# A change to a kernel

A Trainium2 kernel in raw Bass. Each change is traced through the code before it is run; then its result is given, and at the end why.

## The inputs

From the reference program:

~~~python
kernel_name = 'mk_recurrent_d1_jaxref_r4_18acc3'
_drawn_inputs = setup_inputs
def setup_inputs(seed: int=0):
    np.random.seed(seed)
    _w = jnp.asarray
    def _L0_attn_setup():
        import jax, jax.numpy as jnp
        import numpy as np
        B, T, V, D = (4, 512, 512, 128)
        key = jax.random.key(seed)
        ks = jax.random.split(key, 8)
        x = jax.random.normal(ks[0], (B, T, V), dtype=jnp.float32)
        Wq = 0.02 * jax.random.normal(ks[1], (V, D), dtype=jnp.float32)
        Wk = 0.02 * jax.random.normal(ks[2], (3, V, D), dtype=jnp.float32)
        Wv = 0.02 * jax.random.normal(ks[3], (3, V, D), dtype=jnp.float32)
        Wo = 0.02 * jax.random.normal(ks[4], (D, V), dtype=jnp.float32)
        Wg = 0.02 * jax.random.normal(ks[5], (V, 3), dtype=jnp.float32)
        decay_logits = jnp.array([0.0, 3.0, 5.0], dtype=jnp.float32)
        out_scale = jnp.float32(0.1)
        return {'x': x, 'Wq': Wq, 'Wk': Wk, 'Wv': Wv, 'Wo': Wo, 'Wg': Wg, 'decay_logits': decay_logits, 'out_scale': out_scale}
    _L0_attn_in = _L0_attn_setup()
    def _L0_ffn_setup():
        import jax, jax.numpy as jnp
        import numpy as np
        HIDDEN = 512
        INTER = 1376
        LUT_SIZE = 16
        def _ghost_linear(x, idx, lut):
            w = lut[idx]
            return jnp.einsum('bsh,oh->bso', x, w)
        key = jax.random.key(seed)
        k_x, k_lut, k_g, k_u, k_d = jax.random.split(key, 5)
        x = jax.random.normal(k_x, (2, 1024, HIDDEN), dtype=jnp.float32)
        lut = jax.random.normal(k_lut, (LUT_SIZE,), dtype=jnp.float32) * 0.02
        gate_idx = jax.random.randint(k_g, (INTER, HIDDEN), 0, LUT_SIZE, dtype=jnp.int32)
        up_idx = jax.random.randint(k_u, (INTER, HIDDEN), 0, LUT_SIZE, dtype=jnp.int32)
        down_idx = jax.random.randint(k_d, (HIDDEN, INTER), 0, LUT_SIZE, dtype=jnp.int32)
        return {'x': x, 'lut': lut, 'gate_idx': gate_idx, 'up_idx': up_idx, 'down_idx': down_idx}
    _L0_ffn_in = _L0_ffn_setup()
    _d = {'L0_attn_x': _L0_attn_in['x'], 'L0_attn_Wq': _L0_attn_in['Wq'], 'L0_attn_Wk': _L0_attn_in['Wk'], 'L0_attn_Wv': _L0_attn_in['Wv'], 'L0_attn_Wo': _L0_attn_in['Wo'], 'L0_attn_Wg': _L0_attn_in['Wg'], 'L0_attn_decay_logits': _L0_attn_in['decay_logits'], 'L0_attn_out_scale': _L0_attn_in['out_scale'], 'L0_ffn_lut': _L0_ffn_in['lut'], 'L0_ffn_gate_idx': _L0_ffn_in['gate_idx'], 'L0_ffn_up_idx': _L0_ffn_in['up_idx'], 'L0_ffn_down_idx': _L0_ffn_in['down_idx']}
    _x0 = _d['L0_attn_x']
    _d['L0_attn_x'] = jax.random.normal(jax.random.fold_in(jax.random.key(seed), 1), (8, 1024, 512), dtype=_x0.dtype)
    del _x0
    return _d
def setup_inputs(seed=0):
    import zlib
    import numpy as np
    out = dict(_drawn_inputs(seed))
    spreads = {}
    factors = {}
    for name, (base, spread) in spreads.items():
        noise = np.random.default_rng([zlib.crc32(name.encode()), seed]).standard_normal(out[name].shape)
        drawn = base * np.exp(spread * noise) if base else spread * noise
        out[name] = jnp.asarray(drawn.astype(out[name].dtype))
    for name, factor in factors.items():
        out[name] = (out[name] * factor).astype(out[name].dtype)
    return out
~~~

## The kernel

This version passes the check below. Parts that the changes do not touch are left out, as marked.

~~~python
from contextlib import ExitStack
import concourse.bass as bass
from concourse import mybir
ALU = mybir.AluOpType
ACT = mybir.ActivationFunctionType
AX = mybir.AxisListType
F32 = mybir.dt.float32
F16 = mybir.dt.float16
I32 = mybir.dt.int32
P = 128
BANK = 512
GT = 4
GRP = GT * P
# ... lines 14 to 20 left out
QP = -14
SP = -16
HP = -(7 + 2 * WP + XP)
def attention_ffn_kernel(nc, x, idx, lut, wq, wk, wv, wo, wg, decay_logits, out_scale, out):
    NTOK, V = x.shape
    D = wq.shape[1]
    NH = wk.shape[0]
    KC = V // P
    F = 1376
    FC = -(-F // P)
    FM = [min(P, F - m * P) for m in range(FC)]
    T = 1024
# ... lines 33 to 38 left out
    HALF = GRP // 2
    HV = V // 2
    NSET = -(-FC // 2)
    NP = 7
    NPG = NSET * NP
    MS = [[m for m in (2 * s, 2 * s + 1) if m < FC] for s in range(NSET)]
    MW = [P * len(ms) for ms in MS]
# ... lines 46 to 55 stand in the diff
    NSLOT = -(-ND // 2)
    NSEQ = NPG + NE * NSLOT
    RING = 2 * NP
    assert FC == 2 * ND + 1 and GPB * NSEQ % RING == 0
# ... lines 60 to 69 stand in the diff
    NDIR = 5
    UNITS = [("down", b) for b in range(whole, whole + NDIR)]
    SETS = [5, 2, 3, 4, 1, 0]
# ... lines 73 to 81 left out
    NU = len(UNITS)
# ... lines 83 to 104 left out
    PIECES, MIDDLE = {}, {}
# ... lines 106 to 120 left out
    for k, (bank, chain, other) in CHAIN.items():
# ... lines 122 to 131 left out
    LATE = 3
    ORDERED = [piece for u in range(NU + LATE) for piece in MIDDLE.get(u, []) + PIECES.get(u, [])]
# ... lines 134 to 141 left out
    before = {}
    for n, (s, op, part) in enumerate(ORDERED):
        BUSY[s, op, part] = before.get(bank_of(s, op), 0)
        before[bank_of(s, op)] = n + 1
# ... lines 146 to 175 left out
    with ExitStack() as ctx:
        def sb(name, shape, dt):
            return ctx.enter_context(nc.sbuf_tensor(name, shape, dt))
        def ps(name, dt=F32):
            return ctx.enter_context(nc.psum_tensor(name, [P, BANK], dt))
# ... lines 181 to 188 stand in the diff
        x_next = sb("x_next", [P, GT, V], F32)
        x_out = sb("x_out", [P, GT, V], F32)
        xp = sb("xp", [P, 2, V], F32)
        xhat_half = sb("xhat_half", [P, GT, 2, V], F16)
        xt = sb("xt", [P, 2, 2 * KC, GRP], F16)
# ... lines 194 to 196 left out
        chalf = sb("chalf", [P, 2, 2, 4 * HV], F16)
# ... lines 198 to 224 left out
        fade_v = sb("fade_v", [P, NH], F32)
        nhalf = sb("nhalf", [P, GT], F32)
        WO, LUT = 4, 5
# ... lines 228 to 245 left out
        logit = sb("logit", [P, GT, NH], F32)
# ... lines 247 to 263 left out
        eye4 = mask[:, 0].rearrange("p (q c) -> p q c", q=CG)
        HB = 2 * ND * NE * HALF * 2
# ... lines 266 to 277 stand in the diff
            return at[k].bitcast(F16).rearrange("p (s j c) -> p s j c", s=2, **dims)
        h = at["h"].bitcast(F16).rearrange("p (a s e t) -> p a s e t", a=2, s=ND, e=NE)
        qk_hi, qk_lo = (halves("qk", j=1 + NH)[:, s] for s in range(2))
        v_hi, v_lo = (halves("v", j=GT)[:, s] for s in range(2))
        vb_hi, vb_lo = (halves("vb", j=GT)[:, s] for s in range(2))
        ht = at["vb"].bitcast(F16)[:, HD:HD + 2 * GRP].rearrange("p (a t) -> p a t", a=2)
        cb = at["cb"].rearrange("p (b m t) -> p b m t", b=6, m=2)
        XC, YC, ZC, SC = (cb[:, 0], cb[:, 1]), cb[:, 2], cb[:, 3], (cb[:, 4], cb[:, 5])
        C11, P5, C12, C22, C21 = cb[:, 0], cb[:, 2], cb[:, 3], cb[:, 4], cb[:, 1]
# ... lines 287 to 310 stand in the diff
                 xhat_half[:, :, :, :].rearrange("p t a (b c) -> p (t a) b c", b=2)]
        a21 = tt[:, 0:2].rearrange("p c v -> p (c v)").bitcast(F16).rearrange("p (s c) -> p s c", s=2)
        n_ix = CG * BANK // 2
        spare = x_out[:, :, :].rearrange("p t v -> p (t v)")
        codes = [spare[:, n:n + n_ix].bitcast(F16).rearrange("p (q c) -> p q c", q=CG) for n in (0, n_ix)]
        for half in (xt[:, 1].rearrange("p k t -> p (k t)"), chalf[:, :, :, :].rearrange("p a s v -> p (a s v)")):
            codes += [half[:, n:n + CG * BANK].rearrange("p (q c) -> p q c", q=CG) for n in (0, CG * BANK)]
# ... lines 318 to 324 stand in the diff
        s_xn = sem("next_x_in")
        s_xo = sem("x_to_add_in")
# ... lines 327 to 343 left out
        s_scale = sem("scales_ready")
# ... lines 345 to 349 left out
        s_ahi = sem("a_hi_ready")
        s_alo = sem("a_lo_ready")
# ... lines 352 to 355 left out
        s_sum = sem("sum_stored")
        s_wr = [[sem(f"block_written{par}_{p}") for p in range(NP)] for par in range(2)]
        s_dwr = [sem(f"down_blocks_written{k}") for k in range(ND)]
# ... lines 359 to 364 left out
        s_xhi = sem("xhat_hi_ready")
        s_xlo = sem("xhat_lo_ready")
        s_xt = [sem(f"xt_in{t}") for t in range(GT)]
# ... lines 368 to 373 left out
        s_qkl = sem("qk_lo_ready")
        s_pv = sem("v_in_psum")
        s_v = sem("v_hi_ready")
        s_vl = sem("v_lo_ready")
        s_lg = sem("logits_ready")
        s_vb = sem("vb_ready")
        s_vbh = sem("vb_hi_ready")
        s_vbl = sem("vb_lo_ready")
# ... lines 382 to 385 left out
        s_pr = sem("probs_ready")
# ... lines 387 to 389 left out
        s_mix = sem("gated_ready")
# ... lines 391 to 393 left out
        s_st = sem("state_ready")
        s_bl = [sem(f"blend_in{t}") for t in range(GT)]
        s_go = sem("transposes_let_go")
        s_pp = sem("product_in_psum")
        s_e1 = sem("first_copied")
        s_u2 = sem("u2_ready")
        s_u4 = sem("u4_ready")
        s_c22 = sem("c22_ready")
        s_c12 = sem("c12_ready")
        s_c21 = sem("c21_ready")
        s_sg1 = sem("silu1_ready")
# ... lines 405 to 417 left out
        s_ca = sem("down_block_added")
        s_z = sem("attn_ready")
        s_pso = sem("attn_in_psum")
        s_g = sem("g_ready")
        s_y1 = sem("product_ready")
        s_yr = sem("y_ready")
        x_v = x.rearrange("(n t p) v -> n p t v", t=GT, p=P)
        out_v = out.rearrange("(n t p) v -> n p t v", t=GT, p=P)
        f_up = scale_up[:, :].bitcast(F32)
        f_down = scale_down[:, :].bitcast(F32)
# ... lines 428 to 433 left out
        UPDATE = {9: 0, 18: 1, 30: 2}
        ROWS1 = {16: 0, 27: 1}
# ... lines 436 to 442 stand in the diff
        NMIX = 2 * NH
        NRS = 8
        NTT = 4
        NHS = 4
        MATS = [0, 1, 2, 3, WO]
        SQUARE_AT = {17: 0, 18: 1, 19: 2, 20: 3, 21: WO}
        HIGH_AT = {25: 0, 26: 1, 27: 2, 28: 3, 29: WO}
        LOW_AT = {29: 0, 30: 1, 31: 2, 32: 3, 33: WO}
        SCALES_AT = 26
# ... lines 452 to 466 stand in the diff
            return i * GPB + (GPB - 1 - g)
        def width(s):
# ... lines 469 to 482 left out
        block = ctx.enter_context(nc.Block())
        @block.sync
        def _(sp):
# ... lines 486 to 510 left out
            def transpose(dst, src, done):
                sp.sem_inc(s_go, 1)
                sp.dma_start_transpose(dst, src).then_inc(done, 16)
# ... lines 514 to 520 stand in the diff
                    sp.wait_ge(s_cast_down[u[1] - whole - NDIR], 16)
                elif u[0] == "ends":
# ... lines 523 to 627 left out
        def _(pool):
# ... lines 629 to 694 left out
            def heads(ap):
                return ap.rearrange("p (h c) -> p h c", h=NH)
            def group(i, g, last, ahead):
                gi = i * GPB + g
                def low1(s):
                    pool.wait_ge(s_hh1, gi * NSET + s + 1)
                    if s == ND:
                        M = FM[FC - 1]
# ... lines 703 to 706 left out
                def low2(s):
                    pool.wait_ge(s_hh2, gi * NSET + s + 1)
                    if s == ND:
                        M = FM[FC - 1]
# ... lines 711 to 718 left out
                def h_sums2(s):
                    c0 = (gi * ND + s) * NHS
# ... lines 721 to 730 left out
                def fade(n):
# ... lines 732 to 734 left out
                    pool.wait_ge(s_st, gi * GT + n + 1)
                    G_.tensor_tensor(heads(faded[:, :]), heads(state[:, :]),
                                     fade_tile[:, :].unsqueeze(2).broadcast_to([P, NH, P]), ALU.mult).then_inc(s_fade, 1)
                def finish(n):
                    block, t0, v0 = ((C11, 2, 0), (C12, 2, HV), (C22, 0, HV), (C21, 0, 0))[n]
                    to = x_out[:, t0:t0 + 2, v0:v0 + HV]
                    if n == 0:
                        pool.wait_ge(s_xo, 16 * GT * (gi + 1))
# ... lines 743 to 749 stand in the diff
                def x_sums(pair):
                    c0 = (gi * 2 + 2 + pair) * NTT
                    b11, b21 = xp[:, 0, 0:HV], xp[:, 0, HV:V]
                    b12, b22 = xp[:, 1, 0:HV], xp[:, 1, HV:V]
                    pool.wait_ge(s_xh, gi * GT + GT + 2 * pair + 2)
                    G_.tensor_tensor(tt[:, T1], b12, b11, ALU.subtract).then_inc(s_tt, 1)
                    G_.tensor_tensor(tt[:, T3], b22, b12, ALU.subtract).then_inc(s_tt, 1)
                    pool.wait_ge(s_tt, c0 + 1)
# ... lines 758 to 804 left out
        def _(act):
            act.sem_inc(s_g, FREE)
            act.sem_inc(s_z, FREE)
            def copy(dst, src, **kw):
# ... lines 809 to 817 stand in the diff
                if n == WO:
# ... lines 819 to 831 left out
            def store(b):
# ... lines 833 to 840 left out
                else:
# ... lines 842 to 844 left out
                    for n, op in enumerate(ops):
                        if op == A21:
                            if s != SETS[0]:
                                prev = SETS[SETS.index(s) - 1]
# ... lines 849 to 852 left out
            def store_sum(s, op, part):
                act.wait_ge(s_psum, NTH[s, op, part] + 1)
                bank = B[bank_of(s, op)]
# ... lines 856 to 867 left out
                elif s not in SETS:
                    copy(held(s, op, part), bank[:, 0:HV]).then_inc(s_sum, 1)
                else:
                    if part == 0 and EARLY[s]:
                        act.wait_ge(s_wr[s % 2][op], 16 * EARLY[s])
                    copy(held(s, op, part), bank[:, 0:width(s)]).then_inc(s_sum, 1)
            for b in range(NU + LATE):
                for piece in MIDDLE.get(b, ()):
                    store_sum(*piece)
# ... lines 877 to 883 stand in the diff
                    square(SQUARE_AT[b])
                if b in HIGH_AT:
# ... lines 886 to 891 stand in the diff
                gi = i * GPB + g
                if g == 0:
                    copy(warm[:, :], dlog[:, 0:1])
                def x_sums_high(pair):
                    act.wait_ge(s_tt, (gi * 2 + 3 + pair) * NTT)
# ... lines 897 to 902 stand in the diff
                    act.wait_ge(s_pp, made(gi, s, 0))
                    if s == QK:
                        if gi:
# ... lines 906 to 915 stand in the diff
                def qk_high(n):
                    done = ((s_c22, of_set(gi, QK) + 1), (s_pp, made(gi, QK, 4)), (s_c12, of_set(gi, QK) + 1),
                            (s_c21, of_set(gi, QK) + 1))[n]
                    block, j0, t0 = QKB[n]
                    act.wait_ge(*done)
                    if n == 0:
                        act.wait_ge(s_y1, gi * GT + GT)
                    if j0 == 0:
                        copy(q32[:, t0:t0 + HALF], block[:, 0], scale=2.0 ** QP).then_inc(s_q32, 1)
                    copy(qk_hi[:, j0:j0 + 2, t0:t0 + HALF], block, scale=2.0 ** QP).then_inc(s_qk, 1)
# ... lines 926 to 947 stand in the diff
                    q, (M, w) = gi * NSET + s, shape(s)
                    act.wait_ge(s_c12, of_set(gi, s) + 1)
                    nc.scalar.activation(YB[s][0:M, 0:w], YB[s][0:M, 0:w], ACT.Silu,
                                         scale=f_down[0:M, LUT:LUT + 1]).then_inc(s_sg2, 1)
                def high1(s):
                    act.wait_ge(s_h1, gi * NSET + s + 1)
                    if s == ND:
                        M = FM[FC - 1]
# ... lines 956 to 958 left out
                def high2(s):
                    act.wait_ge(s_h2, gi * NSET + s + 1)
                    if s == ND:
                        M = FM[FC - 1]
# ... lines 963 to 996 left out
                def partial(n):
                    to, bank, e = ((C11, 1, E11), (P5, 2, ET1), (C12, 1, EN2), (C22, 1, ET3))[n]
# ... lines 999 to 1005 left out
                def silu_out(n):
                    if n == GT - 1:
                        act.wait_ge(s_pf, gi * 4 + 4)
                        act.wait_ge(s_hl1, gi * NSET + NSET + 2 * FREE)
                        src, dst = FB[1][:, :], C21.rearrange("p m t -> p (m t)")
                    else:
                        act.wait_ge(s_ca, gi * GT + (1, 3, 4)[n] + FREE)
                        src = dst = (C11, C12, C22)[n]
# ... lines 1014 to 1023 stand in the diff
                    x_sums_high(1)
# ... lines 1025 to 1038 left out
        def _(dve):
# ... lines 1040 to 1045 left out
            def step(ins):
                init[0] += 1
                ins.then_inc(s_init, 1)
                dve.wait_ge(s_init, init[0])
# ... lines 1050 to 1091 left out
            def low_part(n, order):
                dve.wait_ge(s_ahi, order + 1)
                if n == WO:
                    src, dst, hi = wo32[:, :], wo_lo[:, :], wo_hi[:, :]
                else:
                    cut = slice(*PARTS[n])
# ... lines 1098 to 1103 stand in the diff
                ins = V_.tensor_scalar(code[:, j:j + 1], pquad[:, :], float(CG * j), None, ALU.add)
                ins.then_inc(s_init, 1)
# ... lines 1106 to 1137 left out
            for b in range(NU + 1):
# ... lines 1139 to 1165 left out
                if b == SCALES_AT:
                    dve.wait_ge(s_sum, NTH["squares", 0, 0] + 1)
                    exponents(gsum[:, :], slice(0, LUT), 40.0, 200.0)
                    shifted(scale_up[:, 0:LUT], up_e[:, 0:LUT], s_scale)
                    down_exponents(slice(0, LUT), FP)
# ... lines 1171 to 1189 stand in the diff
                V_.tensor_scalar(oscale[:, :], oscale[:, :], f_down[:, n:n + 1], 2.0 ** OP[m], ALU.mult,
                                 ALU.mult).then_inc(s_osc, 1)
                dve.wait_ge(s_osc, m + 1)
            dve.wait_ge(s_pow, 3)
            V_.tensor_scalar(fade_q[:, :], fade_t[:, :], 2.0 ** SP, None, ALU.mult).then_inc(s_osc, 1)
            V_.tensor_scalar(fade_v[:, :], fade_s[:, :], 2.0 ** QP, None, ALU.mult).then_inc(s_osc, 1)
            dve.wait_ge(s_osc, 6)
            def heads(ap):
                return ap.rearrange("p (h c) -> p h c", h=NH)
            def spread(col):
                return col[:, :].unsqueeze(2).broadcast_to([P, NH, P])
# ... lines 1201 to 1207 stand in the diff
            def softmax_out(gi):
                n0 = gi * NSM
                dve.wait_ge(s_exp, gi + 1)
                V_.tensor_reduce(lsum[:, :], lexp[:, :, :], AX.X, ALU.add).then_inc(s_sm, 1)
                dve.wait_ge(s_sm, n0 + 3)
                V_.reciprocal(lrs[:, :], lsum[:, :]).then_inc(s_sm, 1)
                dve.wait_ge(s_sm, n0 + 4)
# ... lines 1215 to 1218 left out
            def mix(gi, g, n):
                t = DOWN[n]
                c0 = (gi * GT + n + 1) * NMIX
# ... lines 1222 to 1275 left out
            def update_state(i, g, n):
                if n == GT - 1 and g == GPB - 1:
                    dve.wait_ge(s_pat, (i * GPB + g) * GT + n + 1)
                    V_.memset(state[:, :], 0.0).then_inc(s_st, 1)
# ... lines 1280 to 1283 left out
                V_.tensor_tensor(state[:, :], B[0][:, 0:HD], faded[:, :], ALU.add).then_inc(s_st, 1)
            def group(i, g, last, ahead):
# ... lines 1286 to 1291 stand in the diff
                    xc = XB[s][0:M, 0:w]
                    dve.wait_ge(s_e1, of_set(gi, s) + 1)
                    dve.wait_ge(s_pp, made(gi, s, 1))
                    V_.tensor_tensor(xc, xc, pair(1, s), ALU.subtract).then_inc(s_u2, 1)
                def u4(s):
                    q, (M, w) = gi * NSET + s, shape(s)
                    dve.wait_ge(s_u2, of_set(gi, s) + 1)
                    if s == 0:
                        dve.wait_ge(s_yr, gi * GT + FREE)
                    elif 0 < s < ND:
                        dve.wait_ge(s_h2, q)
                    dve.wait_ge(s_pp, made(gi, s, 2))
                    V_.tensor_tensor(YB[s][0:M, 0:w], pair(3, s), XB[s][0:M, 0:w], ALU.add).then_inc(s_u4, 1)
                def c22(s):
                    q, (M, w) = gi * NSET + s, shape(s)
                    dve.wait_ge(s_u4, of_set(gi, s) + 1)
                    dve.wait_ge(s_pp, made(gi, s, 3))
                    if s == QK and gi:
                        dve.wait_ge(s_yr, gi * GT - GT + 2 + FREE)
                    if s == ND:
                        dve.wait_ge(s_hl2, q - 1 + 2 * FREE)
                    V_.tensor_tensor(ZB[s][0:M, 0:w], pair(2, s), YB[s][0:M, 0:w], ALU.add).then_inc(s_c22, 1)
                def c12(s):
                    q, (M, w) = gi * NSET + s, shape(s)
                    dve.wait_ge(s_c22, of_set(gi, s) + 1)
                    dve.wait_ge(s_pp, made(gi, s, 5))
                    V_.tensor_tensor(YB[s][0:M, 0:w], YB[s][0:M, 0:w], pair(3, s), ALU.subtract).then_inc(s_c12, 1)
                def c21(s):
                    q, (M, w) = gi * NSET + s, shape(s)
                    xc = XB[s][0:M, 0:w]
                    dve.wait_ge(s_pp, made(gi, s, 6))
                    V_.tensor_tensor(xc, pair(2, s), xc, ALU.add).then_inc(s_c21, 1)
                def qk_low(n):
                    block, j0, t0 = QKB[n]
# ... lines 1326 to 1341 left out
                c12(QK)
                qk_low(1)
# ... lines 1344 to 1359 stand in the diff
                    xc = XC[s % 2][0:M, 0:w]
                    dve.wait_ge(s_c21, of_set(gi, s) + 1)
                    dve.wait_ge(s_sg1, q + 1)
                    V_.scalar_tensor_tensor(out=xc, in0=SC[s % 2][0:M, 0:w], scalar=f_hf[0:M, 0:1], in1=xc, op0=ALU.mult,
                                            op1=ALU.mult).then_inc(s_h1, 1)
# ... lines 1365 to 1468 left out
        def _(pe):
# ... lines 1470 to 1555 left out
            def three(bank, pairs, cols, M=P):
                n = 0
                for k, (sh, sl, mh, ml) in enumerate(pairs):
                    for a, b in ((sh, mh), (sh, ml), (sl, mh)):
                        ins = T_.matmul(bank[0:M, 0:cols], a, b, start=(n == 0), stop=(n == 3 * len(pairs) - 1))
                        n += 1
                return ins
            def sum3(out, ah, al, bh, bl):
                T_.matmul(out, ah, bh, start=True, stop=False)
                T_.matmul(out, ah, bl, start=False, stop=False)
                return T_.matmul(out, al, bh, start=False, stop=True)
            def scores(gi, g, n):
# ... lines 1568 to 1575 stand in the diff
                    ins = sum3(B[1][:, h * D:(h + 1) * D], qk_hi[:, 1 + h, cols], qk_lo[:, 1 + h, cols],
                               qk_hi[:, 0, cols], qk_lo[:, 0, cols])
                ins.then_inc(s_psc, 1)
            def retrieve(i, g, n):
                gi = i * GPB + g
                t = DOWN[n]
                cols = slice(t * P, (t + 1) * P)
# ... lines 1583 to 1601 left out
            def product(i, g, s, p):
                gi = i * GPB + g
                xh, xl = xt_hi[:, g], xt_lo[:, g]
                prev = of_set(gi, s)
                fresh = True
# ... lines 1607 to 1626 stand in the diff
                elif p == 5:
                    bank, k0, cols = FB[3], 2, hi
                    pe.wait_ge(s_u4, prev + 1)
# ... lines 1630 to 1642 stand in the diff
                    kb, c0 = QBASE[p]
# ... lines 1644 to 1656 stand in the diff
                ins.then_inc(s_pp, 1)
            def queries_keys(i, g):
                gi = i * GPB + g
                for t in range(GT):
                    pe.wait_ge(s_xt[t], 16 * (gi + FREE))
                for p in range(NP):
                    product(i, g, QK, p)
# ... lines 1664 to 1680 stand in the diff
                        scores(gi, g, SCORES[n])
                    if n in RETRIEVE:
                        retrieve(i, g, RETRIEVE[n])
                def chunk(bank, row, v, fresh):
                    M = FM[FC - 1]
                    pe.wait_ge((s_hl2, s_hl1)[row], gi * NSET + NSET + 2 * FREE)
                    for j in range(2):
                        cols = slice((1 - row) * HALF + j * P, (1 - row) * HALF + (j + 1) * P)
# ... lines 1689 to 1695 left out
                def down(e, bank, fresh=True, more=False):
                    low, c = ((s_hl2, gi * NSET + 2 * FREE) if e < ET1 else
                              (s_hl1, gi * NSET + 2 * FREE) if e == EN4 else (s_hsl, gi * ND + FREE))
                    for k in range(NSLOT):
                        n = NPG + e * NSLOT + k
                        slot = ring_slot(g, n)
# ... lines 1702 to 1756 left out
def kernel(**inputs):
# ... lines 1758 to 1761 left out
    B, T, V = a["attn_x"].shape
    F = a["ffn_gate_idx"].shape[0]
# ... lines 1764 to 1766 left out
    parts = [w.T.reshape(V // 128, 128, F).transpose(1, 0, 2).reshape(128, -1)
             for w in (a["ffn_gate_idx"], a["ffn_up_idx"])]
    parts.append(down.reshape(chunks, 128, V).transpose(1, 0, 2).reshape(128, -1))
    cols = sum(p.shape[1] for p in parts)
# ... lines 1771 to 1788 left out
~~~

## The check

Each version is built for the chip and then run in the instruction-level simulator with its race detector on. The run must end, and the outputs must be finite and agree with the reference within bounds. A version can fail by a data race, a semaphore race, a deadlock, NaN or inf, wrong values, a read of memory that it has not written, or a refusal by the build. The simulator fills memory that was never written with NaN and refuses most reads of bytes that still belong to an earlier tile.

## Change 1, to the kernel above

~~~diff
--- before.py
+++ after.py
@@ -46,10 +46,14 @@
     A11, S2, S1, S3, A12, S4, A22 = range(NP)
     A21 = NP
     T1, T2, T3, T4 = range(4)
-    QK = -1
-    SPG = NSET + 1
+    QK, VG = -2, -1
+    QKV = (1 + 2 * NH) * D + NH
+    CK, CV, CGT = D, (1 + NH) * D, (1 + 2 * NH) * D
+    SPG = NSET + 2
     QSUM = {S1: 0, S2: 1, S3: 2}
     QBASE = {A11: (0, 0), A12: (2, 0), A22: (2, 2 * P), S4: (0, 2 * P)}
+    VH = (NH * D + NH + 1) // 2
+    VBASE = {A11: (0, CV), A12: (2, CV), A22: (2, CV + VH), S4: (0, CV + VH)}
     ND = FC // 2
     E11, E21, ET1, EN2, E22, ET3, EN4, E12 = range(8)
     NE = 7
@@ -60,10 +64,7 @@
     OP = [-QP, -QP, -QP - SP, XP]
     W_DOWN = 2 * KC * F
     assert NBLK * BANK >= W_DOWN + FC * V
-    QKV = (1 + 2 * NH) * D + NH
-    CK, CV, CGT = D, (1 + NH) * D, (1 + 2 * NH) * D
     HD = NH * D
-    VB = [2, 3, 0, 1]
     TILES = [0, 2, 1, 3]
     DOWN = [3, 2, 1, 0]
     whole = W_DOWN // BANK + 1
@@ -181,8 +182,8 @@
         def sem(name):
             return ctx.enter_context(nc.semaphore(name))
         wd = sb("wd", [P, 2, V], F16)
-        a_hi = sb("a_hi", [P, KC, QKV], F16)
-        a_lo = sb("a_lo", [P, KC, QKV], F16)
+        a_hi = sb("a_hi", [P, KC, QKV + 1], F16)
+        a_lo = sb("a_lo", [P, KC, QKV + 1], F16)
         wo_hi = sb("wo_hi", [P, V], F16)
         wo_lo = sb("wo_lo", [P, V], F16)
         ring = sb("ring", [P, 2, NP, 2, BANK], F16)
@@ -266,12 +267,14 @@
         sizes = dict(cb=6 * BANK * 4, qk=(1 + NH) * GRP * 4, v=GT * HD * 4, vb=GT * HD * 4,
                      kn=GT * HD * 4, ph=HD * 4, bl=GRP * 4, h=HB)
         build = UNR * CG * CG * BANK * 2
-        region = sb("region", [P, max(sum(sizes.values()), build + KC * QKV * 4 + 16 * BANK * 2) // 4], F32)
+        region = sb("region", [P, max(sum(sizes.values()), build + KC * (QKV + 1) * 4 + 16 * BANK * 2) // 4], F32)
         at = {}
         pos = 0
         for k, n in sizes.items():
             at[k] = region[:, pos // 4:(pos + n) // 4]
             pos += n
+        B = [ps("B0"), ps("B1"), ps("B2"), ps("B3")]
+        vbank = [v[:, :] for v in B]
         fb = ctx.enter_context(nc.psum_tensor("F", [P, 4, BANK], F32))
         FB = [fb[:, n] for n in range(4)]
         def halves(k, **dims):
@@ -287,24 +290,36 @@
         XB = {n: XC[max(n, 0) % 2] for n in range(QK, NSET)}
         YB = {n: YC if n < ND else XC[ND % 2][:, 1:2] for n in range(QK, NSET)}
         ZB = {n: ZC if n < ND else SC[ND % 2][:, 1:2] for n in range(QK, NSET)}
+        XB[VG], YB[VG], ZB[VG] = (v[:, :, 0:VH] for v in (XC[1], SC[0], SC[1]))
         QKB = ((ZC, 2, HALF), (FB[0].rearrange("p (m t) -> p m t", m=2), 0, 0), (YC, 0, HALF), (XC[0], 2, 0))
         attn = at["qk"].rearrange("p (t v) -> p t v", t=GT)
         blend_t = at["bl"].bitcast(F16).rearrange("p (b s t) -> p b s t", b=GT, s=2)
         k_nat = at["kn"].bitcast(F16).rearrange("p (s j d) -> p s j d", s=2, d=D)
         probs = faded
         pr_half = at["ph"].bitcast(F16).rearrange("p (s t) -> p s t", s=2)
-        vb32 = at["bl"][:, 0:HD]
+        vb32 = at["bl"][:, 0:2 * VH].rearrange("p (t c) -> p t c", t=2)
         n_oh = UNR * CG * CG * BANK // 2
         onehot = region[:, 0:n_oh].bitcast(F16).rearrange("p (u j q c) -> p u j q c", u=UNR, j=CG, q=CG)
-        a32 = region[:, n_oh:n_oh + KC * QKV].rearrange("p (k c) -> p k c", k=KC)
+        a32 = region[:, n_oh:n_oh + KC * (QKV + 1)].rearrange("p (k c) -> p k c", k=KC)
         wo32 = q32
         qs32 = [xp[:, n] for n in range(2)] + [hs[:, 2 * n:2 * n + 2].rearrange("p a t -> p (a t)") for n in range(2)]
         sums = [v.rearrange("p (k c) -> p k c", k=2) for v in qs32]
+        vs32 = chalf[:, :, :, :].rearrange("p a s v -> p (a s v)").bitcast(F32)
+        sums += [vs32[:, 2 * VH * n:2 * VH * (n + 1)].rearrange("p (k c) -> p k c", k=2) for n in range(4)]
+        vsum = [xhat_half[:, 2 + n].rearrange("p s v -> p (s v)") for n in range(2)]
+        vsum.append(region[:, sum(sizes.values()) // 4:sum(sizes.values()) // 4 + 2 * VH].bitcast(F16))
         def qs_half(n, lo):
+            if n % 4 == 3:
+                c = 2 * P if n == 3 else CV + VH
+                return (a_hi, a_lo)[lo][:, 0:2, c:c + (2 * P if n == 3 else VH)]
             if n < 3:
                 return qsum[:, n, lo].rearrange("p (k c) -> p k c", k=2)
-            return (a_hi, a_lo)[lo][:, 0:2, 2 * P:4 * P]
-        staged = region[:, n_oh + KC * QKV:n_oh + KC * QKV + 4 * BANK * 2].bitcast(F16).rearrange(
+            return vsum[n - 4][:, 2 * VH * lo:2 * VH * (lo + 1)].rearrange("p (k c) -> p k c", k=2)
+        VGB = ((ZB[VG], 1, 2), (vbank[0].rearrange("p (m t) -> p m t", m=2)[:, :, 0:VH], 0, 0), (YB[VG], 0, 2),
+               (XB[VG], 1, 0))
+        PIECE = (((0, 0, D), (1, D, VH)), ((1, 0, 2 * D - VH), (2, 2 * D - VH, HD - VH)))
+        WIDE = (VH, HD - VH)
+        staged = region[:, n_oh + KC * (QKV + 1):n_oh + KC * (QKV + 1) + 4 * BANK * 2].bitcast(F16).rearrange(
             "p (k e a c) -> p k e a c", k=2, e=8, a=2)
         stage = [xtc[:, :, :].rearrange("p (e a) c -> p e a c", a=2),
                  xt[:, 0].rearrange("p e (a c) -> p e a c", a=2), staged[:, 0], staged[:, 1],
@@ -318,7 +333,6 @@
         assert len(codes) == SLOTS
         def landed(b):
             return 16 * (b // SLOTS + (b % SLOTS >= NDIR))
-        B = [ps("B0"), ps("B1"), ps("B2"), ps("B3")]
         LUHI = [FB[0], FB[2]]
         LULO = [FB[1], FB[3]]
         LU = [fb[:, 0:2], fb[:, 2:4]]
@@ -436,7 +450,6 @@
         ROWS2 = {17: 0, 27: 1}
         BLEND = {20: 0, 30: 1}
         EXP, GATES = 0, 4
-        XSUMHI = {0: 0}
         XPOSE = {4: 0, 6: 1}
         PARTS = ((0, CK), (CK, CV), (CV, CGT), (CGT, QKV))
         NSM = 6
@@ -452,15 +465,15 @@
         NORM_AT = 8
         XHAT_AT = {13: 0, 14: 1, 16: 2, 17: 3}
         XLOW_AT = {14: 0, 15: 1, 17: 2, 18: 3}
-        QSUM_AT = {NU: (0, 1), NU + 1: (2, 3)}
+        QSUM_AT = {NU: (0, 1), NU + 1: (2, 3), NU + 2: (4, 5, 6, 7)}
         X_AT = 7
         X2_AT, NORM2_AT = 26, 30
         WEIGHTS_AT = {12: 0, 13: 1, 14: 2, 15: 3}
         FREE = 1
         def shape(s):
-            return (P, 2) if s == QK else (FM[MS[s][0]], len(MS[s]))
+            return (P, 2) if s < 0 else (FM[MS[s][0]], len(MS[s]))
         def of_set(gi, s):
-            return gi * SPG + s + 1
+            return gi * SPG + s + 2
         def made(gi, s, p):
             return of_set(gi, s) * NP + p + 1
         def row_group(i, g):
@@ -514,7 +527,7 @@
             def transpose_x(par, j, n):
                 t = TILES[j]
                 sp.wait_ge(s_xlo, n)
-                transpose(xt[:, par, :, t * P:(t + 1) * P], xhat_half[:, t].rearrange("p s v -> p (s v)"), s_xt[t])
+                transpose(xt[:, par, :, t * P:(t + 1) * P], xhat_half[:, j % 2].rearrange("p s v -> p (s v)"), s_xt[t])
             def load_codes(b):
                 u = UNITS[b]
                 if u[0] == "down":
@@ -743,7 +756,7 @@
                     pool.wait_ge(s_y1, gi * GT + n + 1 + GT)
                     G_.tensor_tensor(to, to, block, ALU.add).then_inc(s_yr, 1)
                 def x_low(j):
-                    t = TILES[j]
+                    t = j % 2
                     pool.wait_ge(s_xhi, gi * GT + GT + j + 1)
                     G_.tensor_tensor(xhat_half[:, t, 1], xp[:, j % 2], xhat_half[:, t, 0],
                                      ALU.subtract).then_inc(s_xlo, 1)
@@ -809,9 +822,9 @@
                 return nc.scalar.activation(dst, src, ACT.Copy, **kw)
             act.wait_ge(s_par, 32)
             nc.scalar.activation(decay[:, :], dlog[:, :], ACT.Exp, scale=-1.0).then_inc(s_dec, 1)
-            def x_high(j, n):
+            def x_high(j, n, slot):
                 act.wait_ge(s_xh, n)
-                copy(xhat_half[:, TILES[j], 0], xp[:, j % 2]).then_inc(s_xhi, 1)
+                copy(xhat_half[:, slot, 0], xp[:, j % 2]).then_inc(s_xhi, 1)
             def square(n):
                 if n == 0:
                     act.wait_ge(s_w, 16 * (2 + 2 * NH))
@@ -877,7 +890,7 @@
                 if b < NU:
                     store(b)
                 if b in XHAT_AT:
-                    x_high(XHAT_AT[b], XHAT_AT[b] + 1)
+                    x_high(XHAT_AT[b], XHAT_AT[b] + 1, TILES[XHAT_AT[b]])
                 for piece in PIECES.get(b, ()):
                     store_sum(*piece)
                 if b in SQUARE_AT:
@@ -886,6 +899,9 @@
                     high(HIGH_AT[b])
                 if b in QSUM_AT:
                     for n in QSUM_AT[b]:
+                        if n == 4:
+                            act.wait_ge(s_dwr[ND - 1], 16)
+                            act.wait_ge(s_dwr[3], 16)
                         act.wait_ge(s_scale, 2 + n + 1)
                         copy(qs_half(n, 0), sums[n]).then_inc(s_ahi, 1)
             def group(i, g, last, ahead):
@@ -897,6 +913,8 @@
                     copy(chalf[:, pair, 0], tt[:, :, :].rearrange("p c v -> p (c v)")).then_inc(s_th, 1)
                 def pair(bank, s):
                     M, w = shape(s)
+                    if s == VG:
+                        return vbank[bank].rearrange("p (m t) -> p m t", m=2)[:, :, 0:VH]
                     return FB[bank][:, :].rearrange("p (m t) -> p m t", m=2)[0:M, 0:w]
                 def first_copy(s):
                     q, (M, w) = gi * NSET + s, shape(s)
@@ -906,10 +924,10 @@
                             act.wait_ge(s_yr, gi * GT - GT + 1 + FREE)
                         act.wait_ge(s_dwr[2], 16)
                         act.wait_ge(s_dwr[3], 16)
+                    elif s == VG:
+                        act.wait_ge(s_yr, gi * GT + FREE)
                     else:
                         act.wait_ge(s_hl1, q - 1 + 2 * FREE)
-                    if s == 0:
-                        act.wait_ge(s_yr, gi * GT + FREE)
                     if s >= 2:
                         act.wait_ge(s_hs, (gi * ND + s - 1) * NHS)
                     copy(XB[s][0:M, 0:w], pair(0, s)).then_inc(s_e1, 1)
@@ -926,22 +944,37 @@
                 first_copy(QK)
                 if not last:
                     act.wait_ge(s_dwr[ND - 1], 16)
-                    x_high(0, gi * GT + GT + 1)
-                    x_high(1, gi * GT + GT + 2)
+                    x_high(0, gi * GT + GT + 1, 0)
+                    x_high(1, gi * GT + GT + 2, 1)
                 for n in range(4):
                     qk_high(n)
-                for t in range(GT):
-                    act.wait_ge(s_pv, gi * GT + t + 1)
-                    copy(v_hi[:, t], B[VB[t]][:, 0:HD], scale=2.0 ** QP).then_inc(s_v, 1)
-                    copy(logit[:, t], B[VB[t]][:, HD:HD + NH], scale=f_down[:, 3:4]).then_inc(s_lg, 1)
-                    act.wait_ge(s_vb, gi * GT + t + 1)
-                    copy(vb_hi[:, t], vb32[:, :]).then_inc(s_vbh, 1)
-                    if t in XSUMHI and not last:
-                        x_sums_high(XSUMHI[t])
+                def v_high(n):
+                    done = ((s_c22, of_set(gi, VG) + 1), (s_pp, made(gi, VG, 4)), (s_c12, of_set(gi, VG) + 1),
+                            (s_c21, of_set(gi, VG) + 1))[n]
+                    block, half, t0 = VGB[n]
+                    w, c0 = WIDE[half], half * VH
+                    act.wait_ge(*done)
+                    copy(v_hi[:, t0:t0 + 2, c0:c0 + w], block[:, :, 0:w], scale=2.0 ** QP).then_inc(s_v, 1)
+                    if half:
+                        copy(logit[:, t0:t0 + 2], block[:, :, w:w + NH], scale=f_down[:, 3:4]).then_inc(s_lg, 1)
+                def vb_high(n):
+                    block, half, t0 = VGB[n]
+                    w, c0 = WIDE[half], half * VH
+                    act.wait_ge(s_vb, (gi * 4 + n + 1) * 2)
+                    copy(vb_hi[:, t0:t0 + 2, c0:c0 + w], vb32[:, :, 0:w]).then_inc(s_vbh, 1)
+                first_copy(VG)
+                if not last:
+                    x_sums_high(0)
+                for n in range(4):
+                    v_high(n)
+                    vb_high(n)
                 def silu1(s):
                     q, (M, w) = gi * NSET + s, shape(s)
                     act.wait_ge(s_pp, made(gi, s, 4))
                     act.wait_ge(s_hl2, q - 1 + 2 * FREE)
+                    if s == 0:
+                        act.wait_ge(s_vl, gi * 4 + 4)
+                        act.wait_ge(s_vb, (gi * 4 + 4) * 2)
                     nc.scalar.activation(SC[s % 2][0:M, 0:w], pair(0, s), ACT.Silu,
                                          scale=f_down[0:M, LUT:LUT + 1]).then_inc(s_sg1, 1)
                 def silu2(s):
@@ -1014,10 +1047,12 @@
                     nc.scalar.activation(dst, src, ACT.Silu, scale=f_hf[:, 1:2]).then_inc(s_g, 1)
                 partial(0)
                 if not last:
-                    x_high(2, gi * GT + GT + 3)
+                    act.wait_ge(s_xt[TILES[0]], 16 * (gi + 1 + FREE))
+                    x_high(2, gi * GT + GT + 3, 0)
                 silu_out(0)
                 if not last:
-                    x_high(3, gi * GT + GT + 4)
+                    act.wait_ge(s_xt[TILES[1]], 16 * (gi + 1 + FREE))
+                    x_high(3, gi * GT + GT + 4, 1)
                 partial(1)
                 attn_out(0)
                 if not last:
@@ -1098,6 +1133,8 @@
                     src, dst, hi = a32[:, :, cut], a_lo[:, :, cut], a_hi[:, :, cut]
                 V_.scalar_tensor_tensor(out=dst, in0=src, scalar=f_up[:, n:n + 1], in1=hi, op0=ALU.mult,
                                         op1=ALU.subtract).then_inc(s_alo, 1)
+            for m in (a32, a_hi, a_lo):
+                step(V_.memset(m[:, :, QKV:QKV + 1], 0.0))
             dve.wait_ge(s_const, 1)
             step(V_.tensor_scalar(pquad[:, :], pidx[:, :], CG - 1, None, ALU.bitwise_and))
             for j in range(CG):
@@ -1171,19 +1208,25 @@
                     shifted(scale_down[:, 0:LUT], down_e[:, 0:LUT], s_scale)
                 if b in LOW_AT:
                     low_part(LOW_AT[b], MATS.index(LOW_AT[b]))
+            def weight_sums(parts, c1, c2, w, n0):
+                for n, cut in parts:
+                    step(V_.tensor_scalar(a32[:, :, cut], a32[:, :, cut], f_up[:, n:n + 1], None, ALU.mult))
+                b11, b12, b21, b22 = (a32[:, k:k + 2, c:c + w] for c in (c1, c2) for k in (0, 2))
+                for n, (a, b, op) in enumerate(((b21, b22, ALU.add), (sums[n0], b11, ALU.subtract),
+                                                (b11, b21, ALU.subtract), (sums[n0 + 1], b12, ALU.subtract)), n0):
+                    if n % 2:
+                        dve.wait_ge(s_scale, 2 + n)
+                    V_.tensor_tensor(sums[n], a, b, op).then_inc(s_scale, 1)
+            def sums_low(n0):
+                for n in range(n0, n0 + 4):
+                    dve.wait_ge(s_ahi, len(MATS) + n + 1)
+                    V_.tensor_tensor(qs_half(n, 1), sums[n], qs_half(n, 0), ALU.subtract).then_inc(s_alo, 1)
             dve.wait_ge(s_ahi, len(MATS))
             dve.wait_ge(s_alo, len(MATS))
-            for n, cut in ((0, slice(0, CK)), (1, slice(CK, CV))):
-                step(V_.tensor_scalar(a32[:, :, cut], a32[:, :, cut], f_up[:, n:n + 1], None, ALU.mult))
-            b11, b12, b21, b22 = (a32[:, k:k + 2, c:c + 2 * P] for c in (0, 2 * P) for k in (0, 2))
-            for n, (a, b, op) in enumerate(((b21, b22, ALU.add), (sums[0], b11, ALU.subtract),
-                                            (b11, b21, ALU.subtract), (sums[1], b12, ALU.subtract))):
-                if n in (1, 3):
-                    dve.wait_ge(s_scale, 2 + n)
-                V_.tensor_tensor(sums[n], a, b, op).then_inc(s_scale, 1)
-            for n in range(4):
-                dve.wait_ge(s_ahi, len(MATS) + n + 1)
-                V_.tensor_tensor(qs_half(n, 1), sums[n], qs_half(n, 0), ALU.subtract).then_inc(s_alo, 1)
+            weight_sums(((0, slice(0, CK)), (1, slice(CK, CV))), 0, 2 * P, 2 * P, 0)
+            sums_low(0)
+            weight_sums(((2, slice(CV, CGT)), (3, slice(CGT, QKV))), CV, CV + VH, VH, 4)
+            sums_low(4)
             dve.wait_ge(s_lscale, 3)
             dve.wait_ge(s_par, 32)
             for m, n in enumerate((0, 1, 2, WO)):
@@ -1201,7 +1244,7 @@
             wide = lambda ap: ap[:, :].unsqueeze(2).broadcast_to([P, GT, NH])
             def softmax_in(gi):
                 n0 = gi * NSM
-                dve.wait_ge(s_lg, gi * GT + GT)
+                dve.wait_ge(s_lg, gi * 2 + 2)
                 V_.tensor_reduce(lmax[:, :], logit[:, :, :], AX.X, ALU.max).then_inc(s_sm, 1)
                 dve.wait_ge(s_sm, n0 + 1)
                 V_.tensor_tensor(lsub[:, :, :], logit[:, :, :], wide(lmax), ALU.subtract).then_inc(s_sm, 1)
@@ -1286,6 +1329,8 @@
                 gi = i * GPB + g
                 def pair(bank, s):
                     M, w = shape(s)
+                    if s == VG:
+                        return vbank[bank].rearrange("p (m t) -> p m t", m=2)[:, :, 0:VH]
                     return FB[bank][:, :].rearrange("p (m t) -> p m t", m=2)[0:M, 0:w]
                 def u2(s):
                     q, (M, w) = gi * NSET + s, shape(s)
@@ -1344,16 +1389,30 @@
                 c21(QK)
                 qk_low(2)
                 qk_low(3)
-                for t in range(GT):
-                    dve.wait_ge(s_lg, gi * GT + t + 1)
-                    if t:
-                        dve.wait_ge(s_vbl, gi * GT + t)
-                    V_.tensor_tensor(heads(vb32[:, :]), heads(B[VB[t]][:, 0:HD]), spread(fade_v),
-                                     ALU.mult).then_inc(s_vb, 1)
-                    V_.scalar_tensor_tensor(out=v_lo[:, t], in0=B[VB[t]][:, 0:HD], scalar=2.0 ** QP, in1=v_hi[:, t],
-                                            op0=ALU.mult, op1=ALU.subtract).then_inc(s_vl, 1)
-                    dve.wait_ge(s_vbh, gi * GT + t + 1)
-                    V_.tensor_tensor(vb_lo[:, t], vb32[:, :], vb_hi[:, t], ALU.subtract).then_inc(s_vbl, 1)
+                def v_low(n):
+                    block, half, t0 = VGB[n]
+                    w, c0 = WIDE[half], half * VH
+                    if n:
+                        dve.wait_ge(s_vbl, gi * 4 + n)
+                    for hd, a, b in PIECE[half]:
+                        V_.tensor_scalar(vb32[:, :, a:b], block[:, :, a:b], fade_v[:, hd:hd + 1], None,
+                                         ALU.mult).then_inc(s_vb, 1)
+                    dve.wait_ge(s_v, gi * 4 + n + 1)
+                    V_.scalar_tensor_tensor(out=v_lo[:, t0:t0 + 2, c0:c0 + w], in0=block[:, :, 0:w], scalar=2.0 ** QP,
+                                            in1=v_hi[:, t0:t0 + 2, c0:c0 + w], op0=ALU.mult,
+                                            op1=ALU.subtract).then_inc(s_vl, 1)
+                    dve.wait_ge(s_vbh, gi * 4 + n + 1)
+                    V_.tensor_tensor(vb_lo[:, t0:t0 + 2, c0:c0 + w], vb32[:, :, 0:w], vb_hi[:, t0:t0 + 2, c0:c0 + w],
+                                     ALU.subtract).then_inc(s_vbl, 1)
+                u2(VG)
+                u4(VG)
+                c22(VG)
+                v_low(0)
+                c12(VG)
+                v_low(1)
+                c21(VG)
+                v_low(2)
+                v_low(3)
                 softmax_in(gi)
                 def h1(s):
                     q, (M, w) = gi * NSET + s, shape(s)
@@ -1568,8 +1627,9 @@
                 t = DOWN[n]
                 cols = slice(t * P, (t + 1) * P)
                 if n == 0:
-                    for done in (s_lg, s_vl, s_vbl, s_qkl):
-                        pe.wait_ge(done, gi * GT + GT)
+                    pe.wait_ge(s_lg, gi * 2 + 2)
+                    for done in (s_vl, s_vbl, s_qkl):
+                        pe.wait_ge(done, gi * 4 + 4)
                 else:
                     pe.wait_ge(s_pr, gi * GT + n)
                 for h in range(NH):
@@ -1607,20 +1667,27 @@
                 lo, hi = slice(0, HALF), slice(HALF, GRP)
                 if p == 0:
                     bank, k0, cols = FB[0], 0, lo
-                    pe.wait_ge(*((s_z, gi * GT + FREE) if s == QK else (s_qkl, gi * 4 + 2) if s == 0 else
-                                 (s_sg1, gi * NSET + s)))
+                    pe.wait_ge(*((s_z, gi * GT + FREE) if s == QK else (s_st, gi * GT + 1) if s == VG else
+                                 (s_qkl, gi * 4 + 2) if s == 0 else (s_sg1, gi * NSET + s)))
+                    if s == VG:
+                        pe.wait_ge(s_sum, len(ORDERED))
                 elif p == 1:
                     bank, c = FB[1], T2
-                    pe.wait_ge(*((s_g, gi * GT + FREE) if s == QK else (s_u2, prev)))
+                    if s == VG:
+                        pe.wait_ge(s_alo, len(MATS) + 8)
+                        if gi:
+                            pe.wait_ge(s_pr, gi * GT)
+                    else:
+                        pe.wait_ge(*((s_g, gi * GT + FREE) if s == QK else (s_u2, prev)))
                     if s == QK:
                         pe.wait_ge(s_xtc, 32 * (gi + FREE))
                         pe.wait_ge(s_alo, len(MATS) + 4)
                 elif p == 2:
                     bank, c = FB[3], T1
-                    pe.wait_ge(*((s_ca, gi * GT + FREE) if s == QK else (s_c12, prev)))
+                    pe.wait_ge(*((s_ca, gi * GT + FREE) if s == QK else (s_mix, (gi * GT + 1) * NMIX) if s == VG else (s_c12, prev)))
                 elif p == 3:
                     bank, c = FB[2], T3
-                    pe.wait_ge(*((s_ca, gi * GT + FREE) if s == QK else (s_c21, prev)))
+                    pe.wait_ge(*((s_ca, gi * GT + FREE) if s == QK else (s_mix, (gi * GT + 1) * NMIX) if s == VG else (s_c21, prev)))
                 elif p == 4:
                     bank, k0, cols, fresh = FB[0], 2, lo, False
                     pe.wait_ge(s_e1, prev + 1)
@@ -1630,13 +1697,20 @@
                 else:
                     bank, c, fresh = FB[2], T4, False
                     pe.wait_ge(s_c22, prev + 1)
-                if s != QK:
+                if s == VG:
+                    bank = vbank[FB.index(bank)]
+                if s >= 0:
                     slot = ring_slot(g, s * NP + p)
                     pe.wait_ge(s_ring[slot // NP][slot % NP], ring_in(i, g, s * NP + p))
                 def weights(n, k):
-                    if s != QK:
+                    if s >= 0:
                         w, M = MW[s], FM[MS[s][n]]
                         return [ring[:, slot // NP, slot % NP, hl, k * w + n * P:k * w + n * P + M] for hl in range(2)]
+                    if s == VG:
+                        if p in QSUM:
+                            return [qs_half(4 + QSUM[p], lo)[:, k] for lo in range(2)]
+                        kb, c0 = VBASE[p]
+                        return [a[:, kb + k, c0:c0 + VH] for a in (a_hi, a_lo)]
                     if p in QSUM:
                         at0 = k * 2 * P + n * P
                         return [qsum[:, QSUM[p], hl, at0:at0 + P] for hl in range(2)]
@@ -1644,13 +1718,16 @@
                     return [a[:, kb + k, c0 + n * P:c0 + n * P + P] for a in (a_hi, a_lo)]
                 M, ways = shape(s)
                 for n in range(ways):
-                    out_ = bank[0:M, n * HALF:(n + 1) * HALF]
+                    out_ = bank[0:M, n * HALF:n * HALF + (VH if s == VG else HALF)]
                     for k in range(2):
                         sh, sl = weights(n, k)
                         if p in (0, 4, 5):
                             mh, ml = xh[:, k0 + k, cols], xl[:, k0 + k, cols]
                         else:
                             mh, ml = xtc[:, 2 * c + k], xtc[:, 8 + 2 * c + k]
+                        if s == VG:
+                            toks = slice(n * P, (n + 1) * P)
+                            sh, sl, mh, ml = mh[:, toks], ml[:, toks], sh, sl
                         for a, b in ((sh, mh), (sh, ml), (sl, mh)):
                             ins = T_.matmul(out_, a, b, start=fresh, stop=False, skip_group_check=True)
                             fresh = False
@@ -1664,17 +1741,8 @@
             def group(i, g):
                 gi = i * GPB + g
                 xh, xl = xt_hi[:, g], xt_lo[:, g]
-                for t in range(GT):
-                    cols = slice(t * P, (t + 1) * P)
-                    if t == 0:
-                        pe.wait_ge(s_mix, (gi * GT + 1) * NMIX)
-                        pe.wait_ge(s_sum, len(ORDERED))
-                    elif t == 2:
-                        pe.wait_ge(s_st, gi * GT + 1)
-                    elif t == 3 and gi:
-                        pe.wait_ge(s_pr, gi * GT)
-                    three(B[VB[t]], [(xh[:, k, cols], xl[:, k, cols], a_hi[:, k, CV:QKV], a_lo[:, k, CV:QKV])
-                                         for k in range(KC)], HD + NH).then_inc(s_pv, 1)
+                for p in range(NP):
+                    product(i, g, VG, p)
                 for n in range(NPG):
                     product(i, g, n // NP, n % NP)
                     if n in SCORES:
~~~

### Trace

1. Hunks in order.
 - Constants: VG=-1, QK=-2, SPG=NSET+2, VH, VBASE; VB is dropped.
 - a_hi, a_lo and a32 gain a column.
 - B0..B3 are allocated earlier; vbank views them.
 - XB/YB/ZB[VG] lie in cb blocks 1, 4, 5; vb32 becomes [P,2,VH] in "bl".
 - Four more sums lie in chalf; vsum lies in xhat_half[:,2:4] and the region tail.
 - XSUMHI goes; QSUM_AT gains NU+2; shape and of_set shift.
 - xhat slots become j%2 in transpose_x, x_low and x_high.
 - Scalar engine: first_copy(VG), v_high, vb_high, new waits in silu1 and before x_high(2) and x_high(3).
 - Vector engine: pad memsets, weight_sums, sums_low, v_low.
 - PE: the V loop becomes seven product(VG) calls; the scores waits change.

2. Shapes. NH=3 and D=128 give VH=194, QKV=899, CV=512. CV+VH=706 and 706+194=900=QKV+1, so the second half ends on the pad. `step(V_.memset(m[:, :, QKV:QKV + 1], 0.0))` writes the pad of a32, a_hi and a_lo before any read. PIECE covers head 0 in 0:128 and head 1 in 128:194; then head 1 in 0:62 and head 2 in 62:190. The gates are columns 190:193 of 194. All columns are covered.

3. Scratch space. chalf is 2·2·1024 F16 = 2048 F32; four sums take 1552. xhat_half[:,2] has 1024 halves; hi and lo take 776. "bl" has 512 F32; vb32 takes 388. The third vsum begins at sum(sizes): 12288+8192+6144·3+1536+2048+35840 = 78336 bytes and ends at 79888. The region's other maximum is UNR·16384+14400+16384, and UNR's line is left out. UNR=3 gives 79936, enough, with the slice in the tail of staged[:,1]. UNR=4 would place it over a32. Printed buffers alone come near 128000 bytes, so 96320 more would exceed the roughly 208 KiB that the Trainium skill's SBUF page calls usable. UNR=3 agrees with the added waits on `s_dwr[3]` (staged[:,1]) and `s_dwr[ND - 1]` (xhat_half). This stays an inference.

4. Weight sums. s_scale is 2 after the two scale shifts. Sum n takes it to 3+n; the scalar copy waits 2+n+1, and odd sums wait 2+n. For n=7 the wait is 9, so sums[5] is complete. In-place scaling of a32 follows the waits for s_ahi and s_alo at len(MATS), so earlier high and low readers are finished. PE waits `s_alo, len(MATS) + 8` at VG p=1, before the first sum is used; p=0 reads A11, which the S4 rewrite does not touch.

5. Can the scalar engine stall at b=NU+2? The loop runs to NU+LATE-1=NU+2, so the entry is reached. The vector engine finishes sums_low(0) from copies made at NU and NU+1, then supplies sums 4 to 7. The down-block waits depend on unseen sync-queue lines; first_copy(QK) already waited on blocks 2 and 3, though block 4 is now awaited earlier. No printed cycle appears.

6. Counters. of_set(0,QK)=0, VG=1, set 0=2; made gives 1..7, 8..14, 15... Each of e1, u2, u4, c22, c12, c21 is incremented once for VG, so set 0 waits on prev=2 correctly. With gi=1, QK starts at 8=NSET+2. s_lg rises twice a group (n=0 and n=3 have half=1), matching `gi * 2 + 2`. s_vb rises by 2 per n, matching `(gi * 4 + n + 1) * 2`.

7. PSUM entry into VG. The old loop used B2, B3, B0, B1 with waits s_mix for B2 (B3 following), s_st for B0, s_pr for B1. The new order is p0→B0 with s_st, p1→B1 with s_pr, p2→B3 and p3→B2 with s_mix; s_sum moves to p0. Each removed wait reappears. At p0, p1, p2, p3 and p5 only the first matmul has start; the second token half finds cleared bits and overwrites, as the PSUM page states. p4, p5, p6 wait e1, u4, c22. Operands are [128,128] stationary and [128,194] moving, which is legal.

8. cb reuse. first_copy(VG) waits `s_yr, gi * GT + FREE`, so every finish of the previous group has read C21 and C22. u4(VG) into SC[0] follows through s_e1 and s_u2. Set 0 lost its own s_yr wait in first_copy, but the scalar queue passes VG's first. silu1(0) overwrites SC[0] only after s_vl and s_vb reach the group's totals.

9. v_low against v_high. vb32 is rewritten only after `dve.wait_ge(s_vbl, gi * 4 + n)`, itself after vb_high. v_lo waits s_v. For n=1, block is bank B0 in PSUM: the vector engine's vb32 pieces read it before its s_v wait, and the scalar engine's v_high(1) reads it with only s_pp behind it. Could these overlap? The old code waited s_lg first. The PSUM page says that even two reads from different engines in one bank and quadrant collide. The semaphores leave this pair unordered. In time, vb_high(0) releases v_high(1), while the vector engine still runs vb_lo(0) and c12(VG), two passes over 388 elements, before its read. An overlap looks unlikely, and neither access writes. It remains the main open risk.

10. xhat slots. x_high(2) reuses slot 0 after `s_xt[TILES[0]]` reaches 16·(gi+2), the transpose of next-group tile 0; x_high(3) does the same for slot 1. x_high(0) of a later group follows first_copy(QK), and PE awaited all four s_xt before QK. The first group still fills TILES slots; whether its transposes go through transpose_x is left out, as is the sync queue's order for the new waits. The slot argument on x_high suggests that the shared helper was treated on purpose.

11. Forecast. Counters, shapes, accumulation and buffer reuse close. The riskiest new access is the unordered pair of B0 reads for n=1, a possible bank conflict but not a data conflict; next comes the vsum slice in the region tail, guarded by `act.wait_ge(s_dwr[3], 16)`. No certain failure follows from the printed lines, so a pass is expected with moderate confidence.

Verdict before the run: it passes the check (chance of passing: 64 in 100).

### Result

The version failed with a data race.

~~~text
RaceCondition: Single-core race (core 0)
READ(region) without proper synchronization with prior op WRITE(region) which is DVE instruction #250, but this READ is only synchronized with DVE instructions through #249.
Prior Instruction I-9081 : DVE TensorTensor wait:S[product_in_psum]>=11 out=[dt.float32@region_set+2560:[[19984, 128], [256, 2], [1, 194]]] in=[dt.float32@B2_set:[[512, 128], [256, 2], [1, 194]], dt.float32@region_set+2048:[[19984, 128], [256, 2], [1, 194]]] op=AluOpType.add  update:S[c22_ready]++1
Current Instruction I-9082 : DVE TensorScalarPtr out=[dt.float32@region_set+10112:[[19984, 128], [194, 2], [1, 62]]] in=[dt.float32@region_set+2560:[[19984, 128], [256, 2], [1, 62]], dt.float32@fade_v_set+1:[[3, 128], [1, 1]]] op0=AluOpType.mult reverse0=False op1=AluOpType.bypass reverse1=False apply_transpose=False is_tensor_scalar_addr=False is_scalar_tensor_tensor=False is_tensor_tensor_scan=False negate_second_output=False  update:S[vb_ready]++1
~~~

## Trying a fix

The message pairs two vector instructions. I-9081 (#250) is `c22(VG)`: it adds B2 to YB[VG] and writes ZB[VG] at region offset 2560. I-9082 is the second PIECE[1] multiply of `v_low(0)` (62 columns, `fade_v` column 1), reading from 2560 while synchronized only through #249. `v_low(0)` skips the `if n:` wait, and its `s_v` wait stands after both multiplies; the old loop waited on `s_lg` first. At n=2 and n=3 the `s_vbl` wait already covers `c12` and `c21`; n=1 reads PSUM. The multiplies need completion of `c22`. Moving the `s_v` wait ahead supplies it: `v_high(0)` raises `s_v` only after `s_c22`. A direct `s_c22` wait would also do, but the moved wait additionally orders the two engines' reads of bank B0 at n=1.

~~~diff
--- before.py
+++ after.py
@@ -1395,8 +1395,8 @@
                     if n:
                         dve.wait_ge(s_vbl, gi * 4 + n)
+                    dve.wait_ge(s_v, gi * 4 + n + 1)
                     for hd, a, b in PIECE[half]:
                         V_.tensor_scalar(vb32[:, :, a:b], block[:, :, a:b], fade_v[:, hd:hd + 1], None,
                                          ALU.mult).then_inc(s_vb, 1)
-                    dve.wait_ge(s_v, gi * 4 + n + 1)
                     V_.scalar_tensor_tensor(out=v_lo[:, t0:t0 + 2, c0:c0 + w], in0=block[:, :, 0:w], scalar=2.0 ** QP,
                                             in1=v_hi[:, t0:t0 + 2, c0:c0 + w], op0=ALU.mult,
~~~

The chain `c22` to `s_c22` to `v_high(0)` to `s_v` now precedes both multiplies. No cycle is added: `v_high(n)` needs no `s_vb` of the same n, and `vb_high(n)` follows it. Counts and space stay unchanged. The remaining risk is a later fault hidden by this stop, such as reuse of `xhat_half`, the sync queue's order or numerical bounds, since those lines are partly left out. A pass is more likely than not. Chance of passing: 77 in 100.

The patched version passed the check.

One detail above is wrong: I-9082 is the first `PIECE[1]` multiply, head 1 in columns 0:62 of the block, not the second. The pass confirms that placing the `s_v` wait before the multiplies satisfies the race detector with right values; it was not run on a chip. The patch cures the fault but adds more order than that race needs: for each n, the multiplies now wait for `v_high(n)`, so they can no longer overlap its copy. At n=1 that order also separates the reads of B0, which no run tested alone. The rest of the change stays.

## Why change 1 failed

Queue order on one engine does not complete a write before the next instruction reads it. The detector applies this, and the Trainium skill's VectorE page says that the DRAIN does not make such a pair safe. The removed loop read PSUM behind `s_lg`. Chip harm is unclear: the page measured stale tails and stale [P,1] scalars, whereas this read takes the leading columns of each half.

The trace in hindsight. The forecast of a pass was wrong, and step 9 is where it failed. It checked `v_low` against the Scalar engine only and never asked what orders the write of `ZB[VG]` before the next read on the same queue. Its statement that vb32 is rewritten only after the `s_vbl` wait does not hold at n=0, which `if n:` exempts. Step 9 calling the B0 reads the main open risk, and step 11 finding no certain failure in the printed lines, were therefore wrong too. The contrast was printed: `c12` begins with `dve.wait_ge(s_c22, of_set(gi, s) + 1)`, and `v_high` waits on `s_c22` too. Step 7 listed the removed PE waits, but nobody asked what replaced the Vector engine's `s_lg` wait; before the multiplies at n=0 nothing did.

Step 9's suspicion of unordered B0 reads at n=1 was sound by the PSUM page, which counts reads against reads. Discounting it on likely timing was weak, and its count was slightly off: `vb_lo(0)` has half 1 and covers 2·190 = 380 elements, while `c12(VG)` covers 388. The patched version orders these reads through `s_v`. Step 3's inferred UNR=3 fits the printed row of 19984 words, 79936 bytes.

To carry over. When a rewrite makes a Vector instruction read what an earlier Vector instruction wrote, look for a wait that covers that write's completion, directly or through another engine, above all on a first trip that an `if n:` exempts.
